# A change to a kernel

A Trainium2 kernel in raw Bass. Each change is traced through the code before it is run; then its result is given, and at the end why.

## The inputs

From the reference program:

~~~python
kernel_name = 'mk_seq_preln_d1_jaxref_r4_7b5705'
_drawn_inputs = setup_inputs
def setup_inputs(seed: int=0):
    np.random.seed(seed)
    _w = jnp.asarray
    def _L0_attn_setup():
        import jax, jax.numpy as jnp
        import numpy as np
        D_MODEL = 512
        N_HEADS = 32
        N_KV_HEADS = 8
        D_K = D_MODEL // N_HEADS
        REPS = N_HEADS // N_KV_HEADS
        B, S = (2, 512)
        key = jax.random.key(seed)
        ks = jax.random.split(key, 6)
        sd = 1.0 / np.sqrt(D_MODEL)
        return {'x': jax.random.normal(ks[0], (B, S, D_MODEL), jnp.float32), 'Wq': jax.random.normal(ks[1], (D_MODEL, N_HEADS * D_K), jnp.float32) * sd, 'bq': jnp.zeros((N_HEADS * D_K,), jnp.float32), 'Wk': jax.random.normal(ks[2], (D_MODEL, N_KV_HEADS * D_K), jnp.float32) * sd, 'bk': jnp.zeros((N_KV_HEADS * D_K,), jnp.float32), 'Wv': jax.random.normal(ks[3], (D_MODEL, N_KV_HEADS * D_K), jnp.float32) * sd, 'bv': jnp.zeros((N_KV_HEADS * D_K,), jnp.float32), 'Wo': jax.random.normal(ks[4], (N_HEADS * D_K, D_MODEL), jnp.float32) * sd, 'bo': jnp.zeros((D_MODEL,), jnp.float32)}
    _L0_attn_in = _L0_attn_setup()
    def _L0_ffn_setup():
        import jax, jax.numpy as jnp
        import numpy as np
        NUM_EXPERTS_PER_TOK = 2
        key = jax.random.key(seed)
        k1, k2, k3, k4 = jax.random.split(key, 4)
        B, S, D, O, E = (4, 512, 512, 512, 8)
        x = jax.random.normal(k1, (B, S, D), dtype=jnp.float32)
        gate_w = jax.random.normal(k2, (E, D), dtype=jnp.float32) * (1.0 / np.sqrt(D))
        expert_w = jax.random.normal(k3, (E, O, D), dtype=jnp.float32) * (1.0 / np.sqrt(D))
        expert_b = jax.random.normal(k4, (E, O), dtype=jnp.float32) * 0.01
        return {'x': x, 'gate_w': gate_w, 'expert_w': expert_w, 'expert_b': expert_b}
    _L0_ffn_in = _L0_ffn_setup()
    _d = {'L0_attn_x': _L0_attn_in['x'], 'L0_attn_Wq': _L0_attn_in['Wq'], 'L0_attn_bq': _L0_attn_in['bq'], 'L0_attn_Wk': _L0_attn_in['Wk'], 'L0_attn_bk': _L0_attn_in['bk'], 'L0_attn_Wv': _L0_attn_in['Wv'], 'L0_attn_bv': _L0_attn_in['bv'], 'L0_attn_Wo': _L0_attn_in['Wo'], 'L0_attn_bo': _L0_attn_in['bo'], 'L0_ffn_gate_w': _L0_ffn_in['gate_w'], 'L0_ffn_expert_w': _L0_ffn_in['expert_w'], 'L0_ffn_expert_b': _L0_ffn_in['expert_b']}
    _x0 = _d['L0_attn_x']
    _d['L0_attn_x'] = jax.random.normal(jax.random.fold_in(jax.random.key(seed), 1), (1, 2048, 512), dtype=_x0.dtype)
    del _x0
    return _d
def setup_inputs(seed=0):
    import zlib
    import numpy as np
    out = dict(_drawn_inputs(seed))
    spreads = {'L0_attn_bq': (0.0, 0.312),
     'L0_attn_bk': (0.0, 0.8),
     'L0_attn_bv': (0.0, 0.1),
     'L0_attn_bo': (0.0, 0.1)}
    factors = {'L0_ffn_expert_b': 8.0}
    for name, (base, spread) in spreads.items():
        noise = np.random.default_rng([zlib.crc32(name.encode()), seed]).standard_normal(out[name].shape)
        drawn = base * np.exp(spread * noise) if base else spread * noise
        out[name] = jnp.asarray(drawn.astype(out[name].dtype))
    for name, factor in factors.items():
        out[name] = (out[name] * factor).astype(out[name].dtype)
    return out
~~~

## The kernel

This version passes the check below.

~~~python
from contextlib import ExitStack
import concourse.bass as bass
from concourse import mybir
ALU = mybir.AluOpType
ACT = mybir.ActivationFunctionType
AX = mybir.AxisListType
F32 = mybir.dt.float32
BF16 = mybir.dt.bfloat16
U32 = mybir.dt.uint32
F32R = mybir.dt.float32r
P = 128
EPS = 1e-5
def preln_attention_moe(nc, x, Wq, bq, Wk, bk, Wv, bv, Wo, bo, gate_w, expert_w, expert_b, out):
    _, T, D = x.shape
    E = gate_w.shape[1]
    KVD = Wk.shape[1]
    DK = 16
    G = KVD // DK
    REP = D // KVD
    KD = D // P
    CH = 512
    NC = T // CH
    TT = CH // P
    NKT = T // P
    NKC = T // CH
    N = G * NC
    SCALE = DK ** -0.5
    Q_PART = [0, 1, 2, 0, 1, 0]
    K_PART = [0, 0, 0, 1, 1, 2]
    NTERM = len(Q_PART)
    CROW = NTERM * DK
    SROW = CROW + 3
    SLOTS = 8
    LEAD = 2
    PRING = 16
    UNITS = NKT * REP
    MUNITS = REP * TT * NKC // 2
    q_parts = nc.dram_tensor("q_parts", [3, D, T], BF16).ap()
    k_parts = nc.dram_tensor("k_parts", [3, KVD, T], BF16).ap()
    heads_out = nc.dram_tensor("heads_out", [N + 1, P, TT * REP * DK], F32).ap()
    x_t = x.rearrange("a (n p) d -> p (a n) d", p=P)
    out_t = out.rearrange("a (n p) d -> p (a n) d", p=P)
    with ExitStack() as ctx:
        def sb(name, shape, dt=F32):
            return ctx.enter_context(nc.sbuf_tensor(name, shape, dt))
        def sem(name):
            return ctx.enter_context(nc.semaphore(name))
        bank = ctx.enter_context(nc.psum_tensor("bank", [P, 8, CH], F32))
        v_cur = sb("v_cur", [P, NKT, 2 * DK])
        wo_hi = sb("wo_hi", [P, KD, D], F32R)
        wg_sb = sb("wg_sb", [P, KD, E])
        wg_hi = sb("wg_hi", [P, KD, E], F32R)
        wg_lo = sb("wg_lo", [P, KD, E], F32R)
        be_sb = sb("be_sb", [P, D])
        ident = sb("ident", [P, P])
        bq_sb = sb("bq_sb", [P, KD])
        bk_sb = sb("bk_sb", [P, 1])
        bo_sb = sb("bo_sb", [P, D])
        stats = sb("stats", [P, TT, 6])
        mv = sb("mv", [P, TT, 2])
        std = sb("std", [P, TT])
        rstd = sb("rstd", [P, TT])
        mv2 = sb("mv2", [P, NKT, 2])
        std2 = sb("std2", [P, NKT])
        rstd2 = sb("rstd2", [P, NKT])
        eps_sb = sb("eps_sb", [P, 1])
        exp_warm = sb("exp_warm", [P, 1])
        max_kc = sb("max_kc", [P, MUNITS])
        max_q = sb("max_q", [P, REP * TT])
        negmax = sb("negmax", [REP * TT, P])
        shift = sb("shift", [REP * TT, 3, P], BF16)
        o_acc = sb("o_acc", [P, CH])
        o_rec = sb("o_rec", [P, TT, REP, 1])
        o_norm = sb("o_norm", [P, TT, REP, DK])
        iota_f = sb("iota_f", [P, E])
        xn2 = sb("xn2", [P, 2, D])
        logits = sb("logits", [P, 2, E])
        top = sb("top", [P, 2, 8])
        top_i = sb("top_i", [P, 2, 8], U32)
        top_f = sb("top_f", [P, 2, 2])
        g_exp = sb("g_exp", [P, 2, 3])
        g_w = sb("g_w", [P, 2, 2])
        g_tmp = sb("g_tmp", [P, 2, E])
        g_pad = sb("g_pad", [P, 2, P])
        g_padT = sb("g_padT", [P, 2, P])
        def in_turn(*turns):
            made = []
            for turn in turns:
                with ExitStack() as stack:
                    made.append([stack.enter_context(nc.sbuf_tensor(name, shape, dt)) for name, shape, dt in turn])
            return made
        with nc.sbuf_tensor("we_raw", [P, E, KD, D], F32) as we_raw:
            pass
        we_lo = sb("we_lo", [P, E, KD, D], F32R)
        with nc.sbuf_tensor("wo_raw", [P, KD, D], F32) as wo_raw:
            pass
        wo_lo = sb("wo_lo", [P, KD, D], F32R)
        (arena_q, arena_k, arena_p, v_all), = in_turn(
            [("arena_q", [P, 8192], F32),
             ("arena_k", [P, 8192], F32),
             ("arena_p", [P, 8192], F32),
             ("v_all", [P, NKT, KVD], F32)])
        x2_all = sb("x2_all", [P, NKT, D])
        EA = 6
        we_hi_a = sb("we_hi_a", [P, EA, KD, D], F32R)
        (atT_hi, atT_lo, at), (we_hi_b, x2T_hi, x2T_lo) = in_turn(
            [("atT_hi", [P, KD, CH], F32R), ("atT_lo", [P, KD, CH], F32R), ("at", [P, TT, D], F32)],
            [("we_hi_b", [P, E - EA, KD, D], F32R), ("x2T_hi", [P, 2, KD, P], F32R), ("x2T_lo", [P, 2, KD, P], F32R)])
        def we_hi(e):
            return we_hi_a[:, e, :, :] if e < EA else we_hi_b[:, e - EA, :, :]
        x_all = arena_q[:, 0:8192].rearrange("p (n d) -> p n d", d=D)
        qf = arena_k[:, 1792:4352].rearrange("p (u s) -> p u s", u=5)
        parts = arena_k[:, 4352:8192].bitcast(BF16).rearrange("p (u a s) -> p u a s", u=5, a=3)
        xn = arena_p[:, 0:2048].rearrange("p (n d) -> p n d", d=D)
        xT = arena_p[:, 2048:4096].rearrange("p (k s) -> p k s", k=KD)
        wq_sb = arena_p[:, 4096:6144].rearrange("p (k n) -> p k n", k=KD)
        wk_sb = arena_p[:, 6144:6656].rearrange("p (k n) -> p k n", k=KD)
        wv_sb = arena_p[:, 6656:7168].rearrange("p (k n) -> p k n", k=KD)
        bv_sb = arena_p[:, 7168:7680].rearrange("p (t n) -> p t n", t=TT)
        q_st = arena_q[:, :].bitcast(BF16).rearrange("p (c h s) -> p c h s", c=SLOTS, h=REP)
        q_flat = arena_q[:, :].bitcast(BF16)
        k_st = arena_k[:, :].bitcast(BF16).rearrange("p (g s) -> p g s", g=G)
        k_flat = arena_k[:, :].bitcast(BF16)
        probs = arena_p[:, :].rearrange("p (r s) -> p r s", r=PRING)
        x_dma = [sem(f"x_dma{c}") for c in range(NC)]
        x_ready = sem("x_ready")
        wa_dma = sem("wa_dma")
        wc_dma = sem("wc_dma")
        consts = sem("consts")
        ident_ready = sem("ident_ready")
        iota_ready = sem("iota_ready")
        pool_step = sem("pool_step")
        mv_ready = sem("mv_ready")
        std_ready = sem("std_ready")
        xn_ready = sem("xn_ready")
        t_full = sem("t_full")
        t_evac = sem("t_evac")
        proj_full = sem("proj_full")
        proj_evac = sem("proj_evac")
        v_full = sem("v_full")
        v_evac = sem("v_evac")
        hi_ready = sem("hi_ready")
        parts_ready = sem("parts_ready")
        parts_stored = sem("parts_stored")
        step_n = sem("step_n")
        step_s = sem("step_s")
        k0_dma = sem("k0_dma")
        kr_dma = sem("kr_dma")
        q_dma = sem("q_dma")
        s_full = sem("s_full")
        p_ready = sem("p_ready")
        pv_done = sem("pv_done")
        v_ready = sem("v_ready")
        m_full = sem("m_full")
        m_done = sem("m_done")
        maxq_ready = sem("maxq_ready")
        mT_full = sem("mT_full")
        neg_ready = sem("neg_ready")
        ones_ready = sem("ones_ready")
        step_m = sem("step_m")
        shift_ready = sem("shift_ready")
        shift_dma = sem("shift_dma")
        o_ready = sem("o_ready")
        oT_full = sem("oT_full")
        rec_ready = sem("rec_ready")
        onorm_ready = sem("onorm_ready")
        o_dma = sem("o_dma")
        at_dma = sem("at_dma")
        xr_dma = sem("xr_dma")
        xb_ready = sem("xb_ready")
        wo_split = sem("wo_split")
        we_split = sem("we_split")
        wlo_ready = sem("wlo_ready")
        elo_ready = sem("elo_ready")
        at_full = sem("at_full")
        at_hi = sem("at_hi")
        at_evac = sem("at_evac")
        wo_full = sem("wo_full")
        x2_ready = sem("x2_ready")
        step_c = sem("step_c")
        step_g = sem("step_g")
        mv2_ready = sem("mv2_ready")
        std2_ready = sem("std2_ready")
        xn2_ready = sem("xn2_ready")
        xt_full = sem("xt_full")
        xt_hi = sem("xt_hi")
        xt_evac = sem("xt_evac")
        gl_full = sem("gl_full")
        gl_evac = sem("gl_evac")
        gd_ready = sem("gd_ready")
        ge_ready = sem("ge_ready")
        gw_ready = sem("gw_ready")
        gT_full = sem("gT_full")
        gT_evac = sem("gT_evac")
        y_full = sem("y_full")
        y_done = sem("y_done")
        out_dma = sem("out_dma")
        sp_passed = sem("sp_passed")
        dve_passed = sem("dve_passed")
        YU = E + 1
        YR = 3
        block = ctx.enter_context(nc.Block())
        @block.gpsimd
        def _(pool):
            pool.memset(ident[:, :], 0.0).then_inc(pool_step, 1)
            pool.wait_ge(pool_step, 1)
            pool.affine_select(out=ident[:, :], in_=ident[:, :], compare_op=ALU.not_equal, fill=1.0,
                               base=0, pattern=[[-1, P]], channel_multiplier=1).then_inc(ident_ready, 1)
            pool.iota(iota_f[:, :], [[1, E]], base=0, channel_multiplier=0,
                      allow_small_or_imprecise_dtypes=True).then_inc(iota_ready, 1)
            pool.dma_start(wo_raw[:, :, :], Wo.rearrange("(k p) n -> p k n", p=P)).then_inc(wc_dma, 16)
            pool.dma_start(wg_sb[:, :, :], gate_w.rearrange("(k p) n -> p k n", p=P)).then_inc(wc_dma, 16)
            pool.wait_ge(consts, 5)
            pool.dma_start(be_sb[0:E, :], expert_b).then_inc(wc_dma, 16)
            pool.dma_start(bo_sb[:, :], bo.partition_broadcast(P)).then_inc(wc_dma, 16)
            for e in range(E):
                pool.dma_start(we_raw[:, e, :, :],
                               expert_w[e].rearrange("(k p) n -> p k n", p=P)).then_inc(wc_dma, 16)
            pool.wait_ge(ident_ready, 1)
            pool.wait_ge(iota_ready, 1)
            pool.memset(k_st[CROW:SROW, 0, :], 1.0).then_inc(ones_ready, 1)
            pool.wait_ge(parts_stored, 1 + 16 * 5 * NC)
            pool.wait_ge(ones_ready, 1)
            pool.memset(k_st[CROW:SROW, 1:G, :], 1.0).then_inc(ones_ready, 1)
            pool.wait_ge(ones_ready, 2)
            pool.wait_ge(v_evac, 1 + NC)
            with pool.Fori(0, G) as g:
                pool.wait_ge(pv_done, PRING // REP + NKT * NC * g)
                pool.tensor_copy(v_cur[:, :, 0:DK], v_all[:, :, bass.ds(g * DK, DK)]).then_inc(v_ready, 1)
            pool.wait_ge(wc_dma, 16 * (4 + E))
            pool.wait_ge(s_full, UNITS * N)
            for c in range(NC):
                pool.dma_start(x2_all[:, c * TT:(c + 1) * TT, :], x_t[:, c * TT:(c + 1) * TT, :]).then_inc(xr_dma, 16)
                pool.wait_ge(xr_dma, 16 * (c + 1))
                for t in range(TT):
                    tile = x2_all[:, c * TT + t, :]
                    pool.tensor_tensor(tile, tile, bo_sb[:, :], ALU.add).then_inc(xb_ready, 1)
        @block.sync
        def _(sp):
            for c in range(NC):
                sp.dma_start(x_all[:, c * TT:(c + 1) * TT, :], x_t[:, c * TT:(c + 1) * TT, :]).then_inc(x_dma[c], 16)
            for c in range(NC):
                sp.wait_ge(x_dma[c], 16)
                sp.sem_inc(x_ready, 1)
            def wait_first(s, value):
                sp.wait_ge(s, value)
                sp.sem_inc(sp_passed, 1)
            def store_parts(c, u):
                wait_first(parts_ready, 5 * c + u + 1)
                dst = k_parts if u == 0 else q_parts[:, (u - 1) * P:u * P, :]
                sp.dma_start(dst[:, :, bass.ds(c * CH, CH)].rearrange("a p s -> p a s"),
                             parts[:, u, :, :]).then_inc(parts_stored, 16)
            with sp.Fori(0, NC - 1) as c:
                for u in range(5):
                    store_parts(c, u)
            def load_keys(groups, done):
                for t in range(NTERM):
                    src = k_parts[K_PART[t]].rearrange("(g d) s -> d g s", d=DK)
                    sp.dma_start(k_st[t * DK:(t + 1) * DK, groups, :], src[:, groups, :]).then_inc(done, 16)
            def load_queries(j):
                g, qc, slot = j // NC, j % NC, j % SLOTS
                for t in range(NTERM):
                    src = q_parts[Q_PART[t]].rearrange("(f d) s -> d f s", d=DK)
                    sp.dma_start(q_st[t * DK:(t + 1) * DK, bass.ds(slot, 1), :, :].squeeze(1),
                                 src[:, bass.ds(g * REP, REP), bass.ds(qc * CH, CH)]).then_inc(q_dma, 16)
                wait_first(q_dma, 16 * NTERM * (j + 1))
            def place_shift(j):
                wait_first(shift_ready, j + 1)
                for a in range(3):
                    dst = q_st[CROW + a:CROW + a + 1, bass.ds(j % SLOTS, 1), :, :].squeeze(1)
                    sp.dma_start(dst.rearrange("o h (t q) -> o (h t) q", t=TT),
                                 shift[:, a, :]).then_inc(shift_dma, 16)
                wait_first(shift_dma, 1 + 48 * (j + 1))
            def store_heads(i):
                wait_first(onorm_ready, 1 + i + 1)
                sp.dma_start(heads_out[bass.ds(i, 1)].squeeze(0),
                             o_norm[:, :, :, :].rearrange("p t h d -> p (t h d)")).then_inc(o_dma, 16)
            store_parts(NC - 1, 0)
            sp.wait_ge(parts_stored, 1 + 16 * (5 * (NC - 1) + 1))
            load_keys(slice(0, 1), k0_dma)
            for j in range(LEAD):
                load_queries(j)
            for u in range(1, 5):
                store_parts(NC - 1, u)
            sp.wait_ge(parts_stored, 1 + 16 * 5 * NC)
            load_keys(slice(1, G), kr_dma)
            with sp.Fori(LEAD, SLOTS) as j:
                load_queries(j)
            place_shift(0)
            with sp.Fori(0, N - SLOTS) as i:
                store_heads(i)
                place_shift(i + 1)
                wait_first(s_full, UNITS * (i + 1))
                load_queries(i + SLOTS)
            with sp.Fori(N - SLOTS, N - 2) as i:
                store_heads(i)
                place_shift(i + 1)
            def load_heads(c):
                for g in range(G):
                    sp.dma_start(at[:, :, g * REP * DK:(g + 1) * REP * DK],
                                 heads_out[bass.ds(c + (g * NC + 1), 1)].squeeze(0).rearrange(
                                     "p (t f) -> p t f", t=TT)).then_inc(at_dma, 16)
            sp.wait_ge(o_dma, 1 + 16 * (N - 2))
            sp.wait_ge(v_ready, G)
            load_heads(0)
            store_heads(N - 2)
            place_shift(N - 1)
            for i in (N - 1, N):
                store_heads(i)
            sp.wait_ge(o_dma, 1 + 16 * (N + 1))
            with sp.Fori(1, NC) as c:
                wait_first(at_full, TT * c)
                load_heads(c)
            with sp.Fori(0, NKT) as n:
                wait_first(y_done, YR + YU * (n + 1))
                sp.dma_start(out_t[:, bass.ds(n, 1), :], x2_all[:, bass.ds(n, 1), :]).then_inc(out_dma, 16)
            sp.wait_ge(out_dma, 16 * NKT)
        @block.scalar
        def _(act):
            for s, n in ((t_evac, 2), (proj_evac, 5), (p_ready, 2)):
                act.sem_inc(s, n)
            act.dma_start(wk_sb[:, :, :], Wk.rearrange("(k p) n -> p k n", p=P)).then_inc(wa_dma, 16)
            act.dma_start(wq_sb[:, :, :], Wq.rearrange("(k p) n -> p k n", p=P)).then_inc(wa_dma, 16)
            act.dma_start(wv_sb[:, :, :], Wv.rearrange("(k p) n -> p k n", p=P)).then_inc(wa_dma, 16)
            act.dma_start(bq_sb[:, :], bq).then_inc(wa_dma, 16)
            act.dma_start(bk_sb[:, :], bk).then_inc(wa_dma, 16)
            for t in range(TT):
                act.dma_start(bv_sb[:, t, :], bv.partition_broadcast(P)).then_inc(wa_dma, 16)
            act.wait_ge(consts, 1)
            def evacuate_transposes(n, dst, t):
                act.wait_ge(t_full, n + 1)
                act.activation(dst[:, :, t * P:(t + 1) * P],
                               bank[:, 6 + t % 2, :].rearrange("p (k s) -> p k s", k=KD),
                               ACT.Copy).then_inc(t_evac, 1)
            def deviation(c):
                act.wait_ge(mv_ready, c + 1)
                act.activation(std[:, :], mv[:, :, 1], ACT.Sqrt, bias=eps_sb[:, 0:1]).then_inc(std_ready, 1)
            def project_chunk(c, last):
                for t in range(TT):
                    evacuate_transposes(c * TT + t, xT, t)
                if not last:
                    deviation(c + 1)
                act.wait_ge(parts_stored, 1 + 16 * 5 * c)
                for u in range(5):
                    act.wait_ge(proj_full, 5 * c + u + 1)
                    bias = bk_sb[:, 0:1] if u == 0 else bq_sb[:, u - 1:u]
                    act.activation(qf[:, u, :], bank[:, u, :], ACT.Identity, bias=bias).then_inc(proj_evac, 1)
                    act.wait_ge(proj_evac, 5 + 5 * c + u + 1)
                    act.activation(parts[:, u, 0, :], qf[:, u, :], ACT.Copy).then_inc(hi_ready, 1)
            deviation(0)
            act.wait_ge(wa_dma, 16 * 9)
            with act.Fori(0, NC - 1) as c:
                project_chunk(c, False)
            project_chunk(NC - 1, True)
            act.wait_ge(wc_dma, 16 * (4 + E))
            act.activation(wo_hi[:, :, :], wo_raw[:, :, :], ACT.Copy).then_inc(wo_split, 1)
            act.activation(wg_hi[:, :, :], wg_sb[:, :, :], ACT.Copy).then_inc(wo_split, 1)
            act.activation(exp_warm[:, :], eps_sb[:, :], ACT.Exp)
            with act.Fori(0, N) as i:
                for u in range(UNITS):
                    act.wait_ge(s_full, UNITS * i + u + 1)
                    if u % REP == 0:
                        act.wait_ge(pv_done, NKT * i + u // REP + 1)
                    act.activation(probs[:, u % PRING, :], bank[:, u % 2, :],
                                   ACT.Exp, scale=SCALE).then_inc(p_ready, 1)
            def hi(dst, src):
                return act.activation(dst, src, ACT.Copy)
            def expert_hi(e, dst):
                hi(dst, we_raw[:, bass.ds(e, 1), :, :].squeeze(1)).then_inc(we_split, 1)
            def attention_hi(c):
                for t in range(TT):
                    act.wait_ge(at_full, TT * c + t + 1)
                    hi(atT_hi[:, :, t * P:(t + 1) * P],
                       bank[:, 2 + t % 2, :].rearrange("p (k s) -> p k s", k=KD)).then_inc(at_hi, 1)
            act.wait_ge(pv_done, PRING // REP + NKT * N)
            with act.Fori(0, NC - 1) as c:
                attention_hi(c)
                for q in range(2):
                    expert_hi(2 * c + q, we_hi_a[:, bass.ds(2 * c + q, 1), :, :].squeeze(1))
            attention_hi(NC - 1)
            act.wait_ge(mv2_ready, NC)
            act.activation(std2[:, :], mv2[:, :, 1], ACT.Sqrt, bias=eps_sb[:, 0:1]).then_inc(std2_ready, 1)
            act.wait_ge(wo_full, NKT)
            for e in range(EA, E):
                hi(we_hi(e), we_raw[:, e, :, :]).then_inc(we_split, 1)
            def gate_tile(n, b):
                act.wait_ge(xt_full, n + 1)
                hi(x2T_hi[:, b, :, :], bank[:, 6, :].rearrange("p (k s) -> p k s", k=KD)).then_inc(xt_hi, 1)
                act.wait_ge(gd_ready, n + 1)
                act.activation(g_exp[:, b, 1:2], g_exp[:, b, 0:1], ACT.Exp).then_inc(ge_ready, 1)
                act.wait_ge(gT_full, n + 1)
                act.activation(g_padT[:, b, :], bank[:, 7, P:2 * P], ACT.Copy).then_inc(gT_evac, 1)
            with act.Fori(0, NKT // 2) as m:
                for b in range(2):
                    gate_tile(2 * m + b, b)
        @block.tensor
        def _(pe):
            pe.wait_ge(ident_ready, 1)
            pe.wait_ge(consts, 5)
            def transpose_tile(n, src, ready, t):
                pe.wait_ge(ready, n[0])
                pe.wait_ge(t_evac, n[1])
                for k in range(KD):
                    mm = pe.transpose(bank[:, 6 + t % 2, k * P:(k + 1) * P], src[:, t, k * P:(k + 1) * P], ident[:, :])
                mm.then_inc(t_full, 1)
            with pe.Fori(0, NC) as c:
                for t in range(TT):
                    transpose_tile((c * TT + t + 1, c * TT + t + 1), xn, xn_ready, t)
                pe.wait_ge(wa_dma, 16 * 9)
                pe.wait_ge(t_evac, 2 + TT * (c + 1))
                for u in range(5):
                    pe.wait_ge(proj_evac, 5 * c + u + 1)
                    for k in range(KD):
                        w = wk_sb[:, k, :] if u == 0 else wq_sb[:, k, (u - 1) * P:u * P]
                        mm = pe.matmul(bank[:, u, :], w, xT[:, k, :], start=(k == 0), stop=(k == KD - 1))
                    mm.then_inc(proj_full, 1)
                pe.wait_ge(v_evac, c + 1)
                for t in range(TT):
                    for k in range(KD):
                        mm = pe.matmul(bank[:, 5, t * KVD:(t + 1) * KVD], xT[:, k, t * P:(t + 1) * P],
                                       wv_sb[:, k, :], start=(k == 0), stop=(k == KD - 1))
                mm.then_inc(v_full, 1)
            def max_unit(j, m):
                h, qt, half = m // (2 * TT), m // 2 % TT, m % 2
                pe.wait_ge(m_done, MUNITS * j + m + 1)
                qo = (j % SLOTS) * (REP * CH) + h * CH + qt * P
                for q in range(2):
                    mm = pe.matmul(bank[:, 2 + 2 * (m % 2) + q, :], q_flat[0:CROW, bass.ds(qo, P)],
                                   k_flat[0:CROW, bass.ds((j // NC) * T + (2 * half + q) * CH, CH)],
                                   start=True, stop=True)
                mm.then_inc(m_full, 1)
            def max_transpose(j):
                pe.wait_ge(maxq_ready, j + 1)
                pe.transpose(bank[0:REP * TT, 7, 0:P], max_q[:, :], ident[:, :]).then_inc(mT_full, 1)
            def score_unit(i, u):
                kt, h = u // REP, u % REP
                pe.wait_ge(p_ready, UNITS * i + u + 1)
                qo = (i % SLOTS) * (REP * CH) + h * CH
                pe.matmul(bank[:, u % 2, :], k_flat[0:SROW, bass.ds((i // NC) * T + kt * P, P)],
                          q_flat[0:SROW, bass.ds(qo, CH)], start=True, stop=True).then_inc(s_full, 1)
            def value_product(i, kt):
                pe.wait_ge(p_ready, 2 + UNITS * i + REP * (kt + 1))
                for h in range(REP):
                    mm = pe.matmul(bank[32 * h:32 * h + 32, 6, :], v_cur[:, kt, :],
                                   probs[:, (REP * kt + h) % PRING, :],
                                   start=(kt == 0), stop=(kt == NKT - 1))
                mm.then_inc(pv_done, 1)
            def output_transpose(i):
                pe.wait_ge(o_ready, i + 1)
                pe.wait_ge(neg_ready, min(i, N - 1) + 2 if isinstance(i, int) else i + 2)
                for t in range(TT):
                    mm = pe.transpose(bank[:, 7, t * P:(t + 1) * P], o_acc[:, t * P:(t + 1) * P], ident[:, :])
                mm.then_inc(oT_full, 1)
            pe.wait_ge(proj_evac, 5 + 5 * NC)
            pe.wait_ge(v_evac, 1 + NC)
            pe.wait_ge(t_evac, 2 + NKT)
            pe.wait_ge(k0_dma, 16 * NTERM)
            for j in range(LEAD):
                pe.wait_ge(q_dma, 16 * NTERM * (j + 1))
                for m in range(MUNITS):
                    max_unit(j, m)
                if j < LEAD - 1:
                    max_transpose(j)
            pe.wait_ge(kr_dma, 16 * NTERM)
            pe.wait_ge(ones_ready, 2)
            def round_(i, with_max, with_shift):
                pe.wait_ge(shift_dma, 1 + 48 * (i + 1))
                if with_max:
                    pe.wait_ge(q_dma, 16 * NTERM * (i + LEAD + 1))
                pe.wait_ge(v_ready, i // NC + 1)
                for kt in range(NKT):
                    score_unit(i, REP * kt)
                    score_unit(i, REP * kt + 1)
                    if with_max:
                        max_unit(i + LEAD, 2 * kt)
                    if with_max and kt < NKT - 1:
                        max_unit(i + LEAD, 2 * kt + 1)
                    score_unit(i, REP * kt + 2)
                    score_unit(i, REP * kt + 3)
                    if with_max and kt == NKT - 1:
                        max_unit(i + LEAD, 2 * kt + 1)
                    if kt >= 1:
                        if kt == 1:
                            pe.wait_ge(o_ready, i + 1)
                        value_product(i, kt - 1)
                    if kt == 2:
                        output_transpose(i)
                    if kt == 5 and with_shift:
                        pe.wait_ge(onorm_ready, i + 2)
                        max_transpose(i + 1)
                value_product(i, NKT - 1)
            with pe.Fori(0, N - LEAD) as i:
                round_(i, True, True)
            round_(N - 2, False, True)
            round_(N - 1, False, False)
            output_transpose(N)
            def product(out_, lhs, rhs, first=True, last=True):
                terms = [(lhs[0], rhs[0]), (lhs[1], rhs[0]), (lhs[0], rhs[1])]
                for q, (a, w) in enumerate(terms):
                    for k in range(KD):
                        mm = pe.matmul(out_, a(k), w(k), start=(q == 0 and k == 0), stop=(q == 2 and k == KD - 1))
                return mm
            pe.wait_ge(m_done, 2 + MUNITS * N)
            pe.wait_ge(o_ready, 1 + N)
            pe.wait_ge(p_ready, 2 + UNITS * N)
            pe.wait_ge(wlo_ready, 2)
            with pe.Fori(0, NC) as c:
                pe.wait_ge(at_dma, 16 * G * (c + 1))
                for t in range(TT):
                    pe.wait_ge(at_evac, TT * c + t + 1)
                    for k in range(KD):
                        mm = pe.transpose(bank[:, 2 + t % 2, k * P:(k + 1) * P], at[:, t, k * P:(k + 1) * P], ident[:, :])
                    mm.then_inc(at_full, 1)
                for t in range(TT):
                    pe.wait_ge(at_evac, 2 + TT * c + t + 1)
                    pe.wait_ge(x2_ready, TT * c + t + 1)
                    product(bank[:, 4 + t % 2, :],
                            [lambda k: atT_hi[:, k, t * P:(t + 1) * P], lambda k: atT_lo[:, k, t * P:(t + 1) * P]],
                            [lambda k: wo_hi[:, k, :], lambda k: wo_lo[:, k, :]]).then_inc(wo_full, 1)
            def transpose_x(n, b):
                pe.wait_ge(xn2_ready, n + 1)
                for k in range(KD):
                    mm = pe.transpose(bank[:, 6, k * P:(k + 1) * P], xn2[:, b, k * P:(k + 1) * P], ident[:, :])
                mm.then_inc(xt_full, 1)
            def halves(b):
                return [lambda k: x2T_hi[:, b, k, :], lambda k: x2T_lo[:, b, k, :]]
            def gate_logits(n, b):
                pe.wait_ge(xt_evac, n + 1)
                product(bank[:, 7, 0:E], halves(b),
                        [lambda k: wg_hi[:, k, :], lambda k: wg_lo[:, k, :]]).then_inc(gl_full, 1)
            def transpose_gate(n, b):
                pe.wait_ge(gw_ready, n + 1)
                pe.transpose(bank[:, 7, P:2 * P], g_pad[:, b, :], ident[:, :]).then_inc(gT_full, 1)
            def expert(n, b, e):
                pe.wait_ge(y_done, YU * n + e + 1)
                product(bank[:, e % YR, :], halves(b),
                        [lambda k: we_hi(e)[:, k, :], lambda k: we_lo[:, e, k, :]]).then_inc(y_full, 1)
            def expert_tile(n, b, first, last):
                nb = 1 - b
                for e in range(E):
                    if e == 1 and first:
                        transpose_gate(0, 0)
                    if e == (2 if first else 0) and not last:
                        transpose_x(n + 1, nb)
                    if e == 4 and not last:
                        gate_logits(n + 1, nb)
                    if e == 6 and not last:
                        transpose_gate(n + 1, nb)
                    if first:
                        pe.wait_ge(elo_ready, e + 1)
                    expert(n, b, e)
                pe.wait_ge(gT_evac, n + 1)
                pe.wait_ge(y_done, YU * n + E + 1)
                pe.matmul(bank[:, E % YR, :], g_padT[:, b, :], be_sb[:, :], start=True, stop=True).then_inc(y_full, 1)
            pe.wait_ge(onorm_ready, N + 2)
            transpose_x(0, 0)
            gate_logits(0, 0)
            expert_tile(0, 0, True, False)
            expert_tile(1, 1, False, False)
            with pe.Fori(1, NKT // 2 - 1) as m:
                for b in range(2):
                    expert_tile(2 * m + b, b, False, False)
            expert_tile(NKT - 2, 0, False, False)
            expert_tile(NKT - 1, 1, False, True)
        @block.vector
        def _(dve):
            for s, n in ((v_evac, 1), (parts_stored, 1), (pv_done, PRING // REP), (m_done, 2), (neg_ready, 1),
                         (shift_dma, 1), (o_ready, 1), (onorm_ready, 1), (o_dma, 1), (x2_ready, 2),
                         (at_evac, 2), (y_done, YR)):
                dve.sem_inc(s, n)
            dve.memset(eps_sb[:, :], EPS).then_inc(consts, 1)
            dve.memset(o_acc[:, :], 1.0).then_inc(consts, 1)
            dve.memset(v_cur[:, :, DK:2 * DK], 1.0).then_inc(consts, 1)
            dve.memset(g_pad[:, :, :], 0.0).then_inc(consts, 1)
            dve.memset(be_sb[:, :], 0.0).then_inc(consts, 1)
            def chain(s, base):
                n = [0]
                def link(ins):
                    n[0] += 1
                    ins.then_inc(s, 1)
                    dve.wait_ge(s, base + n[0])
                    dve.sem_inc(dve_passed, 1)
                return link
            STEPS_N, STEPS_S = TT * 2 + 1, 5 * 2
            def normalise_chunk(c):
                link = chain(step_n, STEPS_N * c)
                dve.wait_ge(x_ready, c + 1)
                for t in range(TT):
                    link(dve.bn_stats(stats[:, t, :], x_all[:, bass.ds(c * TT + t, 1), :].squeeze(1)))
                for t in range(TT):
                    link(dve.bn_aggr(mv[:, t, :], stats[:, t, :]))
                dve.sem_inc(mv_ready, 1)
                dve.wait_ge(std_ready, c + 1)
                link(dve.reciprocal(rstd[:, :], std[:, :]))
                if not isinstance(c, int):
                    dve.wait_ge(t_full, TT * c)
                for t in range(TT):
                    dve.tensor_scalar(xn[:, t, :], x_all[:, bass.ds(c * TT + t, 1), :].squeeze(1), mv[:, t, 0:1],
                                      rstd[:, t:t + 1], ALU.subtract, ALU.mult).then_inc(xn_ready, 1)
            def split_chunk(c):
                link = chain(step_s, STEPS_S * c)
                for u in range(5):
                    dve.wait_ge(hi_ready, 5 * c + u + 1)
                    link(dve.tensor_tensor(qf[:, u, :], qf[:, u, :], parts[:, u, 0, :], ALU.subtract))
                    link(dve.tensor_copy(parts[:, u, 1, :], qf[:, u, :]))
                    dve.tensor_tensor(parts[:, u, 2, :], qf[:, u, :], parts[:, u, 1, :],
                                      ALU.subtract).then_inc(parts_ready, 1)
                dve.wait_ge(v_full, c + 1)
                dve.tensor_tensor(v_all[:, bass.ds(c * TT, TT), :], bank[:, 5, :].rearrange("p (t n) -> p t n", t=TT),
                                  bv_sb[:, :, :], ALU.add).then_inc(v_evac, 1)
            normalise_chunk(0)
            with dve.Fori(0, NC - 1) as c:
                normalise_chunk(c + 1)
                split_chunk(c)
            split_chunk(NC - 1)
            dve.wait_ge(wo_split, 2)
            dve.tensor_tensor(wo_lo[:, :, :], wo_raw[:, :, :], wo_hi[:, :, :], ALU.subtract).then_inc(wlo_ready, 1)
            dve.tensor_tensor(wg_lo[:, :, :], wg_sb[:, :, :], wg_hi[:, :, :], ALU.subtract).then_inc(wlo_ready, 1)
            dve.wait_ge(iota_ready, 1)
            def reduce_unit(j, m):
                dve.wait_ge(m_full, MUNITS * j + m + 1)
                dve.reduce_max(max_kc[:, m:m + 1], bank[:, 2 + 2 * (m % 2):4 + 2 * (m % 2), :].rearrange("p a s -> p (a s)"),
                               AX.X).then_inc(m_done, 1)
            def combine_max(j):
                dve.wait_ge(m_done, 2 + MUNITS * (j + 1))
                dve.reduce_max(max_q[:, :], max_kc[:, :].rearrange("p (r c) -> p r c", c=2),
                               AX.X).then_inc(maxq_ready, 1)
            def make_shift(j):
                link = chain(step_m, 3 * j)
                dve.wait_ge(mT_full, j + 1)
                dve.wait_ge(shift_dma, 1 + 48 * j)
                dve.tensor_scalar(negmax[:, :], bank[0:REP * TT, 7, 0:P], -1.0, None, ALU.mult).then_inc(neg_ready, 1)
                dve.wait_ge(neg_ready, 1 + j + 1)
                link(dve.tensor_copy(shift[:, 0, :], negmax[:, :]))
                link(dve.tensor_tensor(negmax[:, :], negmax[:, :], shift[:, 0, :], ALU.subtract))
                link(dve.tensor_copy(shift[:, 1, :], negmax[:, :]))
                dve.tensor_tensor(shift[:, 2, :], negmax[:, :], shift[:, 1, :], ALU.subtract).then_inc(shift_ready, 1)
            def normalise(i):
                dve.wait_ge(oT_full, i + 1)
                dve.wait_ge(o_dma, 1 + 16 * i)
                o = bank[:, 7, :].rearrange("p (t h f) -> p t h f", t=TT, h=REP)
                dve.reciprocal(o_rec[:, :, :, :], o[:, :, :, DK:DK + 1]).then_inc(rec_ready, 1)
                dve.wait_ge(rec_ready, i + 1)
                dve.tensor_tensor(o_norm[:, :, :, :], o[:, :, :, 0:DK], o_rec[:, :, :, :].to_broadcast([P, TT, REP, DK]),
                                  ALU.mult).then_inc(onorm_ready, 1)
            for j in range(LEAD):
                for m in range(MUNITS):
                    reduce_unit(j, m)
                combine_max(j)
                dve.wait_ge(maxq_ready, j + 1)
                if j < LEAD - 1:
                    make_shift(j)
            def round_(i, with_max, with_shift):
                for kt in range(NKT):
                    if with_max:
                        for half in range(2):
                            reduce_unit(i + LEAD, 2 * kt + half)
                    if kt == 2:
                        normalise(i)
                    if kt == 5 and with_shift:
                        make_shift(i + 1)
                if with_max:
                    combine_max(i + LEAD)
                dve.wait_ge(pv_done, PRING // REP + NKT * (i + 1))
                dve.tensor_copy(o_acc[:, :], bank[:, 6, :]).then_inc(o_ready, 1)
                if with_max:
                    dve.wait_ge(maxq_ready, i + LEAD + 1)
            with dve.Fori(0, N - LEAD) as i:
                round_(i, True, True)
            round_(N - 2, False, True)
            round_(N - 1, False, False)
            normalise(N)
            def expert_lo(e, e_hi):
                dve.wait_ge(we_split, e + 1)
                dve.tensor_tensor(we_lo[:, bass.ds(e, 1), :, :].squeeze(1), we_raw[:, bass.ds(e, 1), :, :].squeeze(1), e_hi,
                                  ALU.subtract).then_inc(elo_ready, 1)
            STEPS_C = TT * 2 + 1
            with dve.Fori(0, NC) as c:
                link = chain(step_c, STEPS_C * c)
                for t in range(TT):
                    dve.wait_ge(at_hi, TT * c + t + 1)
                    dst = atT_lo[:, :, t * P:(t + 1) * P]
                    dve.tensor_tensor(dst, bank[:, 2 + t % 2, :].rearrange("p (k s) -> p k s", k=KD),
                                      atT_hi[:, :, t * P:(t + 1) * P], ALU.subtract).then_inc(at_evac, 1)
                for t in range(TT):
                    tile = x2_all[:, bass.ds(c * TT + t, 1), :].squeeze(1)
                    dve.wait_ge(wo_full, TT * c + t + 1)
                    dve.wait_ge(xb_ready, TT * c + t + 1)
                    dve.tensor_tensor(tile, bank[:, 4 + t % 2, :], tile, ALU.add).then_inc(x2_ready, 1)
                    dve.wait_ge(x2_ready, 2 + TT * c + t + 1)
                    dve.sem_inc(dve_passed, 1)
                    link(dve.bn_stats(stats[:, t, :], tile))
                    link(dve.bn_aggr(mv[:, t, :], stats[:, t, :]))
                link(dve.tensor_copy(mv2[:, bass.ds(c * TT, TT), :], mv[:, :, :]))
                dve.sem_inc(mv2_ready, 1)
                expert_lo(c, we_hi_a[:, bass.ds(c, 1), :, :].squeeze(1))
            dve.wait_ge(std2_ready, 1)
            dve.reciprocal(rstd2[:, :], std2[:, :]).then_inc(step_c, 1)
            dve.wait_ge(step_c, STEPS_C * NC + 1)
            def normalise_tile(n, b):
                dve.tensor_scalar(xn2[:, b, :], x2_all[:, bass.ds(n, 1), :].squeeze(1),
                                  mv2[:, bass.ds(n, 1), 0], rstd2[:, bass.ds(n, 1)],
                                  ALU.subtract, ALU.mult).then_inc(xn2_ready, 1)
                dve.wait_ge(xt_hi, n + 1)
                dve.tensor_tensor(x2T_lo[:, b, :, :], bank[:, 6, :].rearrange("p (k s) -> p k s", k=KD),
                                  x2T_hi[:, b, :, :], ALU.subtract).then_inc(xt_evac, 1)
            STEPS_G = 8
            def gate_top2(n, b):
                link = chain(step_g, STEPS_G * n)
                dve.wait_ge(gl_full, n + 1)
                link(dve.tensor_copy(logits[:, b, :], bank[:, 7, 0:E]))
                link(dve.max(top[:, b, :], logits[:, b, :]))
                link(dve.max_index(top_i[:, b, :], top[:, b, :], logits[:, b, :]))
                dve.tensor_tensor(g_exp[:, b, 0:1], top[:, b, 1:2], top[:, b, 0:1], ALU.subtract).then_inc(gd_ready, 1)
                link(dve.tensor_copy(top_f[:, b, :], top_i[:, b, 0:2]))
                return link
            def gate_weights(n, b, link):
                dve.wait_ge(ge_ready, n + 1)
                link(dve.tensor_scalar(g_exp[:, b, 2:3], g_exp[:, b, 1:2], 1.0, None, ALU.add))
                link(dve.reciprocal(g_w[:, b, 0:1], g_exp[:, b, 2:3]))
                link(dve.tensor_tensor(g_w[:, b, 1:2], g_exp[:, b, 1:2], g_w[:, b, 0:1], ALU.mult))
                dve.tensor_scalar(g_tmp[:, b, :], iota_f[:, :], top_f[:, b, 1:2], g_w[:, b, 1:2],
                                  ALU.is_equal, ALU.mult)
                link(dve.tensor_scalar(g_pad[:, b, 0:E], iota_f[:, :], top_f[:, b, 0:1], g_w[:, b, 0:1],
                                       ALU.is_equal, ALU.mult))
                dve.tensor_tensor(g_pad[:, b, 0:E], g_pad[:, b, 0:E], g_tmp[:, b, :], ALU.add).then_inc(gw_ready, 1)
            def add_expert(n, b, e):
                tile = x2_all[:, bass.ds(n, 1), :].squeeze(1)
                dve.wait_ge(y_full, YU * n + e + 1)
                dve.wait_ge(y_done, YR + YU * n + e)
                dve.scalar_tensor_tensor(tile, bank[:, e % YR, :], g_pad[:, b, e:e + 1], tile,
                                         ALU.mult, ALU.add).then_inc(y_done, 1)
            def expert_tile(n, b, first, last):
                nb = 1 - b
                dve.wait_ge(gw_ready, n + 1)
                if not last:
                    normalise_tile(n + 1, nb)
                for e in range(E):
                    if first and e < E - 4:
                        expert_lo(e + 4, we_hi(e + 4))
                    add_expert(n, b, e)
                    if e == 3 and not last:
                        link = gate_top2(n + 1, nb)
                    if e == 4 and not last:
                        gate_weights(n + 1, nb, link)
                tile = x2_all[:, bass.ds(n, 1), :].squeeze(1)
                dve.wait_ge(y_full, YU * n + E + 1)
                dve.wait_ge(y_done, YR + YU * n + E)
                dve.tensor_tensor(tile, bank[:, E % YR, :], tile, ALU.add).then_inc(y_done, 1)
            normalise_tile(0, 0)
            gate_weights(0, 0, gate_top2(0, 0))
            expert_tile(0, 0, True, False)
            expert_tile(1, 1, False, False)
            with dve.Fori(1, NKT // 2 - 1) as m:
                for b in range(2):
                    expert_tile(2 * m + b, b, False, False)
            expert_tile(NKT - 2, 0, False, False)
            expert_tile(NKT - 1, 1, False, True)
_INS = ["L0_attn_x", "L0_attn_Wq", "L0_attn_bq", "L0_attn_Wk", "L0_attn_bk", "L0_attn_Wv", "L0_attn_bv",
        "L0_attn_Wo", "L0_attn_bo", "L0_ffn_gate_w", "L0_ffn_expert_w", "L0_ffn_expert_b"]
def kernel(**inputs):
    import numpy as np
    import concourse.bacc as bacc
    from concourse.bass_utils import run_bass_kernel_spmd
    nc = bacc.Bacc("TRN2", target_bir_lowering=False, num_devices=1)
    arrays, args = {}, []
    for name in _INS:
        a = np.asarray(inputs[name])
        if name == "L0_ffn_expert_w":
            a = a.transpose(0, 2, 1)
        if name == "L0_ffn_gate_w":
            a = a.T
        if name in ("L0_attn_bq", "L0_attn_bk"):
            a = a.reshape(-1, P).T
        a = np.ascontiguousarray(a)
        arrays[f"in_{name}"] = a
        args.append(nc.dram_tensor(f"in_{name}", a.shape, mybir.dt.from_np(a.dtype), kind="ExternalInput").ap())
    out = nc.dram_tensor("out_y", arrays["in_L0_attn_x"].shape, F32, kind="ExternalOutput").ap()
    preln_attention_moe(nc, *args, out)
    r = run_bass_kernel_spmd(nc, [arrays], core_ids=[0])
    return r.results[0]["out_y"]
~~~

## The check

Each version is built for the chip and then run in the instruction-level simulator with its race detector on. The run must end, and the outputs must be finite and agree with the reference within bounds. A version can fail by a data race, a semaphore race, a deadlock, NaN or inf, wrong values, a read of memory that it has not written, or a refusal by the build. The simulator fills memory that was never written with NaN and refuses most reads of bytes that still belong to an earlier tile.

## Change 1, to the kernel above

~~~diff
--- before.py
+++ after.py
@@ -34,6 +34,11 @@
     LEAD = 2
     PRING = 16
     UNITS = NKT * REP
+    SBANKS = [0, 1, 7]
+    RING = [("score", u) for u in range(UNITS)]
+    RING.insert(REP * 3, ("outputs", 0))
+    RING.insert(REP * 6 + 1, ("maxima", 0))
+    assert len(RING) % len(SBANKS) == 0
     MUNITS = REP * TT * NKC // 2
     q_parts = nc.dram_tensor("q_parts", [3, D, T], BF16).ap()
     k_parts = nc.dram_tensor("k_parts", [3, KVD, T], BF16).ap()
@@ -199,6 +204,9 @@
         dve_passed = sem("dve_passed")
         YU = E + 1
         YR = 3
+        def ring_bank(entry):
+            return SBANKS[RING.index(entry) % len(SBANKS)]
+        B_OUT, B_MAX = ring_bank(("outputs", 0)), ring_bank(("maxima", 0))
         block = ctx.enter_context(nc.Block())
         @block.gpsimd
         def _(pool):
@@ -317,7 +325,7 @@
             sp.wait_ge(out_dma, 16 * NKT)
         @block.scalar
         def _(act):
-            for s, n in ((t_evac, 2), (proj_evac, 5), (p_ready, 2)):
+            for s, n in ((t_evac, 2), (proj_evac, 5), (p_ready, 3)):
                 act.sem_inc(s, n)
             act.dma_start(wk_sb[:, :, :], Wk.rearrange("(k p) n -> p k n", p=P)).then_inc(wa_dma, 16)
             act.dma_start(wq_sb[:, :, :], Wq.rearrange("(k p) n -> p k n", p=P)).then_inc(wa_dma, 16)
@@ -361,7 +369,7 @@
                     act.wait_ge(s_full, UNITS * i + u + 1)
                     if u % REP == 0:
                         act.wait_ge(pv_done, NKT * i + u // REP + 1)
-                    act.activation(probs[:, u % PRING, :], bank[:, u % 2, :],
+                    act.activation(probs[:, u % PRING, :], bank[:, ring_bank(("score", u)), :],
                                    ACT.Exp, scale=SCALE).then_inc(p_ready, 1)
             def hi(dst, src):
                 return act.activation(dst, src, ACT.Copy)
@@ -431,15 +439,26 @@
                 mm.then_inc(m_full, 1)
             def max_transpose(j):
                 pe.wait_ge(maxq_ready, j + 1)
-                pe.transpose(bank[0:REP * TT, 7, 0:P], max_q[:, :], ident[:, :]).then_inc(mT_full, 1)
+                pe.transpose(bank[0:REP * TT, B_MAX, 0:P], max_q[:, :], ident[:, :]).then_inc(mT_full, 1)
+            def ring_bank_free(i, entry):
+                r = RING.index(entry) - len(SBANKS)
+                kind, u = RING[r]
+                if r < 0:
+                    pe.wait_ge(p_ready, UNITS * i + u - UNITS + len(SBANKS) + 1)
+                elif kind == "score":
+                    pe.wait_ge(p_ready, len(SBANKS) + UNITS * i + u + 1)
+                elif kind == "outputs":
+                    pe.wait_ge(onorm_ready, 2 + i)
+                else:
+                    pe.wait_ge(neg_ready, min(i, N - 2) + 3 if isinstance(i, int) else i + 3)
             def score_unit(i, u):
                 kt, h = u // REP, u % REP
-                pe.wait_ge(p_ready, UNITS * i + u + 1)
+                ring_bank_free(i, ("score", u))
                 qo = (i % SLOTS) * (REP * CH) + h * CH
-                pe.matmul(bank[:, u % 2, :], k_flat[0:SROW, bass.ds((i // NC) * T + kt * P, P)],
+                pe.matmul(bank[:, ring_bank(("score", u)), :], k_flat[0:SROW, bass.ds((i // NC) * T + kt * P, P)],
                           q_flat[0:SROW, bass.ds(qo, CH)], start=True, stop=True).then_inc(s_full, 1)
             def value_product(i, kt):
-                pe.wait_ge(p_ready, 2 + UNITS * i + REP * (kt + 1))
+                pe.wait_ge(p_ready, len(SBANKS) + UNITS * i + REP * (kt + 1))
                 for h in range(REP):
                     mm = pe.matmul(bank[32 * h:32 * h + 32, 6, :], v_cur[:, kt, :],
                                    probs[:, (REP * kt + h) % PRING, :],
@@ -447,9 +466,12 @@
                 mm.then_inc(pv_done, 1)
             def output_transpose(i):
                 pe.wait_ge(o_ready, i + 1)
-                pe.wait_ge(neg_ready, min(i, N - 1) + 2 if isinstance(i, int) else i + 2)
-                for t in range(TT):
-                    mm = pe.transpose(bank[:, 7, t * P:(t + 1) * P], o_acc[:, t * P:(t + 1) * P], ident[:, :])
+                if isinstance(i, int) and i == N:
+                    pe.wait_ge(p_ready, len(SBANKS) + UNITS * N)
+                else:
+                    ring_bank_free(i, ("outputs", 0))
+                for t in range(TT):
+                    mm = pe.transpose(bank[:, B_OUT, t * P:(t + 1) * P], o_acc[:, t * P:(t + 1) * P], ident[:, :])
                 mm.then_inc(oT_full, 1)
             pe.wait_ge(proj_evac, 5 + 5 * NC)
             pe.wait_ge(v_evac, 1 + NC)
@@ -469,24 +491,28 @@
                     pe.wait_ge(q_dma, 16 * NTERM * (i + LEAD + 1))
                 pe.wait_ge(v_ready, i // NC + 1)
                 for kt in range(NKT):
+                    last = kt == NKT - 1
                     score_unit(i, REP * kt)
                     score_unit(i, REP * kt + 1)
                     if with_max:
                         max_unit(i + LEAD, 2 * kt)
-                    if with_max and kt < NKT - 1:
-                        max_unit(i + LEAD, 2 * kt + 1)
                     score_unit(i, REP * kt + 2)
-                    score_unit(i, REP * kt + 3)
-                    if with_max and kt == NKT - 1:
-                        max_unit(i + LEAD, 2 * kt + 1)
+                    if last:
+                        if with_max:
+                            max_unit(i + LEAD, 2 * kt + 1)
+                        score_unit(i, REP * kt + 3)
                     if kt >= 1:
                         if kt == 1:
                             pe.wait_ge(o_ready, i + 1)
                         value_product(i, kt - 1)
+                    if not last:
+                        if with_max:
+                            max_unit(i + LEAD, 2 * kt + 1)
+                        score_unit(i, REP * kt + 3)
                     if kt == 2:
                         output_transpose(i)
                     if kt == 5 and with_shift:
-                        pe.wait_ge(onorm_ready, i + 2)
+                        ring_bank_free(i, ("maxima", 0))
                         max_transpose(i + 1)
                 value_product(i, NKT - 1)
             with pe.Fori(0, N - LEAD) as i:
@@ -502,7 +528,7 @@
                 return mm
             pe.wait_ge(m_done, 2 + MUNITS * N)
             pe.wait_ge(o_ready, 1 + N)
-            pe.wait_ge(p_ready, 2 + UNITS * N)
+            pe.wait_ge(p_ready, len(SBANKS) + UNITS * N)
             pe.wait_ge(wlo_ready, 2)
             with pe.Fori(0, NC) as c:
                 pe.wait_ge(at_dma, 16 * G * (c + 1))
@@ -629,7 +655,7 @@
                 link = chain(step_m, 3 * j)
                 dve.wait_ge(mT_full, j + 1)
                 dve.wait_ge(shift_dma, 1 + 48 * j)
-                dve.tensor_scalar(negmax[:, :], bank[0:REP * TT, 7, 0:P], -1.0, None, ALU.mult).then_inc(neg_ready, 1)
+                dve.tensor_scalar(negmax[:, :], bank[0:REP * TT, B_MAX, 0:P], -1.0, None, ALU.mult).then_inc(neg_ready, 1)
                 dve.wait_ge(neg_ready, 1 + j + 1)
                 link(dve.tensor_copy(shift[:, 0, :], negmax[:, :]))
                 link(dve.tensor_tensor(negmax[:, :], negmax[:, :], shift[:, 0, :], ALU.subtract))
@@ -638,7 +664,7 @@
             def normalise(i):
                 dve.wait_ge(oT_full, i + 1)
                 dve.wait_ge(o_dma, 1 + 16 * i)
-                o = bank[:, 7, :].rearrange("p (t h f) -> p t h f", t=TT, h=REP)
+                o = bank[:, B_OUT, :].rearrange("p (t h f) -> p t h f", t=TT, h=REP)
                 dve.reciprocal(o_rec[:, :, :, :], o[:, :, :, DK:DK + 1]).then_inc(rec_ready, 1)
                 dve.wait_ge(rec_ready, i + 1)
                 dve.tensor_tensor(o_norm[:, :, :, :], o[:, :, :, 0:DK], o_rec[:, :, :, :].to_broadcast([P, TT, REP, DK]),
~~~

### Trace

**Step 1, hunks.**
1. `SBANKS = [0, 1, 7]` and the list `RING` (scores plus one "outputs" and one "maxima" entry) are new.
2. `ring_bank`, `B_OUT` and `B_MAX` are new.
3. The initial credit of `p_ready` goes from 2 to 3.
4. The ACT Exp reads `ring_bank(("score", u))` instead of `u % 2`.
5. `max_transpose` writes `B_MAX`. `ring_bank_free` is new and `score_unit` uses it. The `value_product` offset becomes `len(SBANKS)`.
6. `output_transpose` writes `B_OUT`, loses its `neg_ready` wait and takes `ring_bank_free`, or a full `p_ready` wait at i == N.
7. PE `round_` moves the second max unit and the fourth score behind `value_product`. The `onorm_ready` wait at kt 5 becomes `ring_bank_free`.
8. The wait before the output projection takes the new offset.
9. DVE `make_shift` reads `B_MAX`, and `normalise` reads `B_OUT`.

**Step 2, the ring in numbers.** NKT = 16, REP = 4, UNITS = 64, MUNITS = 32, N = 32. The first insert is at 12, the second at 25, and the length is 66 = 3·22, so the assert holds. Scores 0..11 sit at 0..11, outputs at 12, scores 12..23 at 13..24, maxima at 25, scores 24..63 at 26..65. So `B_OUT` = SBANKS[0] = bank 0 and `B_MAX` = SBANKS[1] = bank 1. PE emits `output_transpose` at kt 2 after scores 8..11 and `max_transpose` at kt 5 after scores 20..23. Issue order and ring order agree.

**Step 3, does the wrap wait hold?** Entry 0 gives r = -3, RING[63] = score 61, in bank 0 as well. The wait is 64i + 61 − 64 + 4 = 64i + 1. After Exp 61 of round i−1, `p_ready` is 3 + 64(i−1) + 62 = 64i + 1, which is exact. Entries 1 and 2 need 64i + 2 and 64i + 3. In round 0 the values 1, 2, 3 are met by the credit of 3. The intermediate constant is negative at i = 0 but the sum is positive; how the builder folds it is not printed.

**Step 4, first use of the banks.** Banks 0 and 1 held projections, and `pe.wait_ge(proj_evac, 5 + 5 * NC)` covers them. Bank 7 held input transposes, and `pe.wait_ge(t_evac, 2 + NKT)` covers it. The prelude's `max_transpose(0)` now writes bank 1, and `make_shift(0)` reads it. Score 1 of round 0 overwrites bank 1 on a credit alone: can it overtake that read? Round 0 begins with `pe.wait_ge(shift_dma, 1 + 48 * (i + 1))`. Those DMAs follow `shift_ready`, which DVE raises after its own wait on `neg_ready` for the reading `tensor_scalar`. The read is therefore ordered first, although the explicit `neg_ready` wait is gone from `output_transpose`.

**Step 5, outputs in bank 0.** Entry 12 has r = 9, score 9, bank 0, with wait 3 + 64i + 10: Exp 9 is finished. Entry 15, score 14, has r = 12, "outputs", and waits `onorm_ready` ≥ 2 + i. That starts at 1 and `normalise(i)` raises it to 2 + i. The earlier reciprocal read is also complete, because DVE waits `rec_ready` before the multiply. The wait moves from kt 5 to kt 3: can it hang? DVE needs reductions 4 and 5 and `oT_full`; PE issues max units 4 and 5 and the transpose within kt 2. `o_dma` ≥ 1 + 16i needs stores through i−1, which SP issued before `place_shift(i)`. It proceeds.

**Step 6, maxima in bank 1.** Entry 25 has r = 22, score 21, bank (22 % 3) = 1, with wait 3 + 64i + 22. Entry 28, score 26, waits `neg_ready` ≥ i + 3. The credit is 1 and `make_shift(i+1)` brings it to i + 3. DVE reaches it after reductions 10 and 11, whose max units PE issues in kt 5. In round 30 the value is 33; `make_shift(31)` gives 33.

Round 31 has no shift, and min(31, 30) + 3 = 33 is already met, so score 26 has no wait of its own on Exp 21, which read bank 1. Does another wait cover it? Score 24 is at 26, r = 23, score 22, wait 3 + 64i + 23. ACT is strict FIFO by the Trainium skill's PSUM page, so 23 completions of the round include Exp 21, and PE passes that wait earlier in its program. This gap is covered.

**Step 7, the reordered PE round.** At kt ≥ 1 the order is 4kt, 4kt+1, max, 4kt+2, `value_product(kt−1)`, max, 4kt+3; the last kt puts max and score 63 before the product. Scores still go out as 0..63, so `s_full` counts match ACT. Score 4kt+2 needs at most Exp 4kt−1, or DVE evacuation of the inserted entries. `value_product(kt−1)` needs 3 + 64i + 4kt, meaning Exp through 4kt−1, all already fed. ACT at u = 4kt needs `pv_done` ≥ 16i + kt + 1; with credit 4 that is product kt−4. Ring slots of `probs` are reused at the same distance of 16. No cycle appears.

At kt 1, `o_ready` needs DVE to copy bank 6 of the previous round. That follows product 15 of that round, and the preceding max unit 2 needs only reduction 0, which comes after the copy and not through a later PE instruction. DVE `combine_max` gets unit 31 before product 15. No hang there.

**Step 8, last trips.** `output_transpose(32)` waits `o_ready` ≥ 33 and `p_ready` ≥ 3 + 2048, so all scores are read. `normalise(31)` read bank 0 before score 14 of round 31. The later bank users include gate logits in bank 7, after the full `p_ready` wait, and experts in banks 0 to 2, after `pe.wait_ge(onorm_ready, N + 2)`, which is `normalise(32)`. The projection uses banks 2 to 5 behind `m_done`. All `p_ready` offsets of 2 became 3; none remains.

**Step 9, PSUM bits and operands.** The skill's PSUM page says `first_mm` clears bits over the whole bank on the quadrants written. Scores use start and stop in a single matmul over a full bank; value products stay alone in bank 6. Transposes do not accumulate across instructions, so no open group is cut. Operand shapes and engines are unchanged, and `bank` has index 7. Every Exp reads 512 columns that its own score wrote; bank 1's 16 partitions are written before `make_shift` reads them.

**Step 10, forecast.** No fault was found. The riskiest new access is score 26 of the final round into bank 1, closed by score 24's wait on Exp 22; next is score 1 of round 0, closed by the `shift_dma` wait. Remaining doubt rests on the race detector's view of transitive order and on the negative constant in a loop expression. A pass is expected.

Verdict before the run: it passes the check (chance of passing: 88 in 100).

### Result

The version passed the check.

## Why change 1 passed

A near version deadlocked:

~~~text
DeadlockException: Deadlock detected!
simulate(): machine quiescent with 14 timeline(s) still parked — deadlock:
  The program has branches, so an instruction said to be still to come may never run.
  Core 0: PE is stuck at I-2686 (Matmult, kernel.py:471): p_ready (Sem129) is 2051 and must be >= 2061. Everything found on this core that adds to it has run; ACT I-1065 (Activation, kernel.py:372) is the last in program order.
  Core 0: DVE is stuck at I-4271 (EventSemaphore, just before kernel.py:665): oT_full (Sem142) is 32 and must be >= 33. PE I-2689 (Matmult, kernel.py:471) would add 1, but comes 3 instructions after I-2686, where PE is stuck.
[cut]
~~~

From that version to this one:

~~~diff
--- before.py
+++ after.py
@@ -467,5 +467,8 @@
             def output_transpose(i):
                 pe.wait_ge(o_ready, i + 1)
-                ring_bank_free(i, ("outputs", 0))
+                if isinstance(i, int) and i == N:
+                    pe.wait_ge(p_ready, len(SBANKS) + UNITS * N)
+                else:
+                    ring_bank_free(i, ("outputs", 0))
                 for t in range(TT):
                     mm = pe.transpose(bank[:, B_OUT, t * P:(t + 1) * P], o_acc[:, t * P:(t + 1) * P], ident[:, :])
~~~

The place most easily broken is the extra call `output_transpose(N)` after the last round. No scores exist for a round 32, so a wait on one can never be met.

The code gives the count: `p_ready` has a credit of 3, and ACT adds 64 per round for 32 rounds, so it stops at 3 + 2048 = 2051. In the near version the call reached `ring_bank_free(i, ("outputs", 0))` with i = 32. Outputs is ring entry 12, and entry 9 is score 9, so the wait is 3 + 2048 + 9 + 1 = 2061. The message shows PE stuck on exactly that: "p_ready (Sem129) is 2051 and must be >= 2061", with every adder already run. DVE then sits in `normalise(N)` at `oT_full` 32 of 33.

This version branches on `i == N` and waits `len(SBANKS) + UNITS * N` = 2051, the last value reached. That also means every score bank has been read before bank 0 is rewritten.

Inside the rounds, ring order equals PE issue order, and each bank's previous reader is waited for, directly or through an earlier wait.

On a chip. No chip run of this version is shown, and a pass in the simulator leaves that open.

The trace in hindsight. The forecast was right. Step 8 decides it: `output_transpose(32)` waits "`p_ready` ≥ 3 + 2048", and ACT's last increment reaches 2051. It did not say that the ordinary ring wait would demand 2061 there, and step 10 named score 26 as the riskiest access instead, so the sharpest risk was covered without being singled out.

Recounted: ring entries 12 and 25, banks 0 and 1, 64i + 1 for the wrap, `onorm_ready` 2 + i, `neg_ready` 33 in rounds 30 and 31, and `o_ready` 33 all hold. 

The pass settles, for the simulator, the two doubts of step 10: transitive order and the negative intermediate constant, which step 3 left open as builder behaviour not printed.

To carry over. When a helper's semaphore wait is computed from a round index, evaluate it for any extra call past the last round and compare it with the final value that the increments can reach.
